# A change to a kernel

A Trainium2 kernel in Tile for eight cores. Each change is traced through the code before it is run; then its result is given, and at the end why.

## The inputs

From the reference program:

~~~python
kernel_name = 'mk_seq_preln_d1_jaxref_r8_046dd5'
~~~

The reference program's inputs, by name, type and shape, before any split over the cores:

~~~text
L0_attn_hidden_states: bfloat16 [8, 512, 256]
L0_attn_q_w: bfloat16 [2048, 256]
L0_attn_q_b: bfloat16 [2048]
L0_attn_k_w: bfloat16 [2048, 256]
L0_attn_k_b: bfloat16 [2048]
L0_attn_v_w: bfloat16 [2048, 256]
L0_attn_v_b: bfloat16 [2048]
L0_attn_a_w: bfloat16 [16, 256]
L0_attn_a_b: bfloat16 [16]
L0_attn_b_w: bfloat16 [16, 256]
L0_attn_b_b: bfloat16 [16]
L0_attn_og_w: bfloat16 [2048, 256]
L0_attn_o_w: bfloat16 [256, 2048]
L0_attn_o_b: bfloat16 [256]
L0_ffn_w_fc: bfloat16 [640, 256]
L0_ffn_w_proj: bfloat16 [256, 640]
~~~

## The kernel

This version passes the check below.

~~~python
import concourse.bass as bass
import concourse.tile as tile
from concourse import mybir
from concourse.masks import make_identity
F32 = mybir.dt.float32
BF16 = mybir.dt.bfloat16
AF = mybir.ActivationFunctionType
ALU = mybir.AluOpType
NH, D, H, L = 16, 128, 256, 512
NT = L // 128
HF = 640
NF = HF // 128
BLOCKS = [(0, 1), (2,), (3,)]
NB = len(BLOCKS)
LN_EPS = 1e-5
NORM_EPS2 = float(D) * 1e-24
def input_shard_spec():
    return {"L0_attn_hidden_states": (("core_a", "core_b", "hbm"), None, None)}
def kernel(tc, ins, outs):
    nc = tc.nc
    x_d = ins["L0_attn_hidden_states"][0]
    out_d = outs[0]
    import contextlib
    with contextlib.ExitStack() as es:
        cst = es.enter_context(tc.sbuf_pool(name="cst", bufs=1))
        wk = es.enter_context(tc.sbuf_pool(name="wk", bufs=4))
        ps = es.enter_context(tc.psum_pool(name="ps", bufs=4))
        dr = es.enter_context(tc.tile_pool(name="dr", bufs=1, space=bass.MemoryType.DRAM))
        def mm(shape, dtype=F32, name="mm"):
            return ps.tile(shape, dtype, tag="mm", name=name)
        def opb(c, shape, name="op"):
            return ps.tile(shape, F32, tag=f"op{c}", name=name, bufs=1)
        ET = mybir.EngineType
        es.enter_context(tc.manual_schedule(engines={ET.PE, ET.Activation, ET.DVE, ET.Pool, ET.SP}))
        xt = cst.tile([128, NT, H], BF16, name="xt")
        xv = x_d.rearrange("(t p) f -> p t f", p=128)
        nc.sync.dma_start(out=xt[:, 0:2, :], in_=xv[:, 0:2, :])
        nc.scalar.dma_start(out=xt[:, 2:4, :], in_=xv[:, 2:4, :])
        qkb_row = cst.tile([32, D], BF16, name="qkb_row")
        nc.scalar.dma_start(out=qkb_row[0:16, :], in_=ins["L0_attn_q_b"][:].rearrange("(h d) -> h d", d=D))
        nc.scalar.dma_start(out=qkb_row[16:32, :], in_=ins["L0_attn_k_b"][:].rearrange("(h d) -> h d", d=D))
        wT = {}
        for nm in ("q", "k", "v", "og"):
            wT[nm] = cst.tile([128, 2, NH * D], BF16, name=f"w{nm}T")
        bwT = cst.tile([128, 2, NH], BF16, name="bwT")
        owT = cst.tile([128, NH, H], BF16, name="owT")
        fcT = cst.tile([128, 2, HF], BF16, name="fcT")
        pjT = cst.tile([128, NF, H], BF16, name="pjT")
        vb = cst.tile([128, NH * D], BF16, name="vb")
        ob = cst.tile([128, H], BF16, name="ob")
        bb = cst.tile([128, NH], BF16, name="bb")
        def wload(nm, g):
            sl = slice(g * 512, (g + 1) * 512)
            nc.sync.dma_start_transpose(out=wT[nm][:, :, sl], in_=ins[f"L0_attn_{nm}_w"][sl, :])
        def owload(g):
            nc.sync.dma_start_transpose(out=owT[:, g * 4:(g + 1) * 4, :],
                                        in_=ins["L0_attn_o_w"][:, g * 512:(g + 1) * 512])
        def wrest(nm):
            dst, src = {"fc": (fcT, "L0_ffn_w_fc"), "pj": (pjT, "L0_ffn_w_proj"),
                        "bw": (bwT, "L0_attn_b_w")}[nm]
            nc.sync.dma_start_transpose(out=dst[:], in_=ins[src][:, :])
        wload("q", 0)
        wload("k", 0)
        wrest("bw")
        nc.sync.dma_start(out=bb[:], in_=ins["L0_attn_b_b"][:].partition_broadcast(128))
        for g in range(1, 4):
            wload("q", g)
            wload("k", g)
        wload("v", 0)
        wload("og", 0)
        nc.sync.dma_start(out=vb[:], in_=ins["L0_attn_v_b"][:].partition_broadcast(128))
        nc.sync.dma_start(out=ob[:], in_=ins["L0_attn_o_b"][:].partition_broadcast(128))
        wrest("fc")
        wrest("pj")
        wload("og", 1)
        wload("v", 1)
        owload(0)
        owload(1)
        late = [lambda: (wload("og", 2), wload("v", 2), owload(2)),
                lambda: (wload("og", 3), wload("v", 3), owload(3)), lambda: None, lambda: None]
        wz = cst.tile([128, 512], BF16, name="wz")
        nc.vector.memset(wz[:], 0.0)
        eps_t = cst.tile([128, 1], F32, name="eps_t")
        nc.vector.memset(eps_t[:], LN_EPS)
        ones_c = cst.tile([128, 1], BF16, name="ones_c")
        nc.vector.memset(ones_c[:], 1.0)
        ones_f = cst.tile([128, 128], F32, name="ones_f")
        nc.gpsimd.memset(ones_f[:], 1.0)
        ptz = [cst.tile([128, 8, 128], BF16, name=f"pt{i}") for i in range(2)]
        for one in ptz:
            nc.gpsimd.memset(one[:], 0.0)
        dummy = cst.tile([128, 1], F32, name="dummy")
        nc.scalar.activation(dummy[:], eps_t[:], AF.Sqrt)
        ident = cst.tile([128, 128], BF16, name="ident")
        make_identity(nc, ident[:])
        mask = cst.tile([128, 64], BF16, name="mask")
        nc.gpsimd.memset(mask[:], 1.0)
        for c in range(2):
            half = mask[c * 64:(c + 1) * 64, :]
            nc.gpsimd.affine_select(out=half, in_=half, compare_op=ALU.is_ge, fill=0.0, base=0,
                                    pattern=[[1, 64]], channel_multiplier=-1)
        def warm(n, cols=512):
            wps = mm([128, 512], name="warm")
            for _ in range(n):
                nc.tensor.matmul(wps[:, 0:cols], lhsT=wz[:, 0:128], rhs=wz[:, 0:cols], start=True, stop=True)
        warm(10)
        I32 = mybir.dt.int32
        def rsqrt_steps(eng, w, y, n, nm):
            ti = wk.tile([128, n], I32, name=f"nt{nm}", bufs=2)
            a = wk.tile([128, n], F32, name=f"na{nm}", bufs=2)
            eng.tensor_scalar(ti[:], w.bitcast(I32), 1, None, ALU.arith_shift_right)
            yield
            eng.tensor_scalar(y.bitcast(I32), ti[:], -1.0, 1597463007.0, ALU.mult, ALU.add)
            yield
            for _ in range(2):
                eng.tensor_tensor(a[:], y, y, ALU.mult)
                yield
                eng.scalar_tensor_tensor(a[:], a[:], -0.5, w, ALU.mult, ALU.mult)
                yield
                eng.scalar_tensor_tensor(y, a[:], 1.5, y, ALU.add, ALU.mult)
                yield
        def normalize(eng, dst, src, mean, rs):
            if eng == "act":
                nb = wk.tile([128, 1], F32, name="nb")
                nc.vector.scalar_tensor_tensor(nb[:], mean, -1.0, rs, ALU.mult, ALU.mult)
                nc.scalar.activation(dst, src, AF.Identity, scale=rs, bias=nb[:])
            else:
                eng.tensor_scalar(dst, src, mean, rs, ALU.subtract, ALU.mult)
        hsT = cst.tile([128, 2, L], BF16, name="hsT")
        mv1 = cst.tile([128, NT, 2], F32, name="mv1")
        rs1 = cst.tile([128, NT], F32, name="rs1")
        st1 = wk.tile([128, NT, 6], F32, name="st1", bufs=1)
        def stats(*ts):
            for t in ts:
                nc.vector.bn_stats(out=st1[:, t, :], in_=xt[:, t, :])
        def aggr(*ts):
            for t in ts:
                nc.vector.bn_aggr(out=mv1[:, t, :], in_=st1[:, t, :])
        def std(half):
            hl = slice(2 * half, 2 * half + 2)
            nc.scalar.activation(rs1[:, hl], mv1[:, hl, 1], AF.Sqrt, bias=eps_t[:])
        def rstd(half):
            hl = slice(2 * half, 2 * half + 2)
            nc.vector.reciprocal(rs1[:, hl], rs1[:, hl])
        def norm_T(t, copy):
            hs = wk.tile([128, H], BF16, name="hs1")
            normalize(nc.vector, hs[:], xt[:, t, :], mv1[:, t, 0:1], rs1[:, t:t + 1])
            tp = mm([128, 2, 128], BF16, name="tp1")
            for kb in range(2):
                nc.tensor.transpose(tp[:, kb, :], hs[:, kb * 128:(kb + 1) * 128], ident[:])
            copy(hsT[:, :, t * 128:(t + 1) * 128], tp[:])
        stats(0, 1)
        aggr(0, 1)
        std(0)
        stats(2, 3)
        rstd(0)
        aggr(2, 3)
        std(1)
        norm_T(0, nc.scalar.copy)
        warm(1, 256)
        norm_T(1, nc.scalar.copy)
        rstd(1)
        warm(1, 256)
        norm_T(2, nc.scalar.copy)
        norm_T(3, nc.vector.tensor_copy)
        bps = opb(0, [128, 512], name="bps")[:].bitcast(BF16)[:, 0:32]
        nc.tensor.transpose(bps, qkb_row[:], ident[0:32, 0:32])
        qkb = cst.tile([128, 32], F32, name="qkb")
        nc.vector.tensor_copy(qkb[:], bps)
        side = []
        def pull(n, big=False):
            for _ in range(n):
                ready = [one for one in side if one[1] == 0 or (big and one[1] < 0)]
                for one in side:
                    if one[1] > 0:
                        one[1] -= 1
                for one in sorted(ready, key=lambda one: (one[2], one[3] == turn[0])):
                    try:
                        if one[1] < 0:
                            big = False
                        one[1] = next(one[0]) or 0
                        turn[0] += 1
                        one[3] = turn[0]
                        break
                    except StopIteration:
                        side.remove(one)
        turn = [1]
        def add(gen, rank=1):
            side.append([gen, 0, rank, 0])
        qT = cst.tile([128, NH, L], BF16, name="qT")
        kT = cst.tile([128, NH, L], BF16, name="kT")
        ssq = {}
        rn = cst.tile([128, 4, 2, 4, NT], F32, name="rn")
        rqd = dr.tile([64, 128], BF16, name="rqd")
        rqbc = cst.tile([128, NH, L], BF16, name="rqbc")
        sqs = {}
        K_ON_DVE = (0, 1, 2, 3, 5, 8, 11, 14)
        Q_SQ_DVE = (4, 7, 9, 12, 14, 15)
        def qk_proj(h):
            pp = []
            for j in range(2):
                p = (opb(j, [128, L], name="qk") if h % 3 == 2 else mm([128, L], name="qk"))[:]
                pp.append(p)
            w = L // 2 if h == 0 else L
            for c in range(0, L, w):
                for j, nm in enumerate("qk"):
                    for kb in range(2):
                        nc.tensor.matmul(pp[j][:, c:c + w], lhsT=wT[nm][:, kb, h * D:(h + 1) * D],
                                         rhs=hsT[:, kb, c:c + w], start=kb == 0, stop=kb == 1,
                                         skip_group_check=True)
            for j, dst in enumerate((qT, kT)):
                p = pp[j]
                bias = qkb[:, j * 16 + h:j * 16 + h + 1]
                if j == 1 and h in K_ON_DVE:
                    nc.vector.tensor_scalar(dst[:, h, :], p, bias, None, ALU.add)
                    pull(1)
                else:
                    nc.scalar.activation(dst[:, h, :], p, AF.Identity, bias=bias)
        xob = cst.tile([128, NT, H], BF16, name="xob")
        def qk_sq(h):
            for j in (1, 0):
                dst = (qT, kT)[j]
                sq = wk.tile([128, L], BF16, name=f"sq{j}")
                eng = nc.gpsimd if j == 0 and h not in Q_SQ_DVE else nc.vector
                eng.tensor_tensor(sq[:], dst[:, h, :], dst[:, h, :], ALU.mult)
                if eng is nc.vector:
                    pull(1)
                sqs[h, j] = sq
        def qk_sums(h):
            if h % 4 == 0:
                ssq[h // 4] = ps.tile([128, 2, 4, NT], F32, name="ssq", tag="y", bufs=2)
            for j in (1, 0):
                sq = sqs.pop((h, j))
                for t in range(NT):
                    nc.tensor.matmul(ssq[h // 4][:, j, h % 4, t:t + 1], lhsT=sq[:, t * 128:(t + 1) * 128],
                                     rhs=ones_c[:], start=True, stop=True)
        bz = cst.tile([128, NT, NH], F32, name="bz")
        beta = cst.tile([128, NH, NT], F32, name="beta")
        rkb = cst.tile([128, NH, NT], F32, name="rkb")
        def norm_begin(g):
            w = wk.tile([128, 32], F32, name="nw", bufs=2)
            nc.vector.tensor_scalar(w[:], ssq[g][:].rearrange("p a h t -> p (a h t)"), NORM_EPS2, None,
                                    ALU.max)
            return w
        def norm_steps(g, w):
            y = rn[:, g, :, :, :].rearrange("p a h t -> p (a h t)")
            yield from rsqrt_steps(nc.vector, w[:], y, 32, "n")
            rqb = wk.tile([128, 16], BF16, name="rqb", bufs=2)
            nc.vector.tensor_copy(rqb[:], rn[:, g, 0, :, :].rearrange("p h t -> p (h t)"))
            nc.vector.tensor_tensor(rkb[:, g * 4:(g + 1) * 4, :], rn[:, g, 1, :, :],
                                    beta[:, g * 4:(g + 1) * 4, :], ALU.mult)
            yield 6
            rqp = mm([16, 128], BF16, name="rqp")
            nc.tensor.transpose(rqp[:], rqb[:], ident[:])
            yield 2
            rqs = wk.tile([16, 128], BF16, name="rqs", bufs=2)
            nc.vector.tensor_copy(rqs[:], rqp[:])
            nc.sync.dma_start(out=rqd[g * 16:(g + 1) * 16, :], in_=rqs[:])
            src = rqd[g * 16:(g + 1) * 16, :].rearrange("a b -> (a b)")
            nc.sync.dma_start(out=rqbc[:, g * 4:(g + 1) * 4, :].rearrange("p h l -> p (h l)"),
                              in_=src.partition_broadcast(128))
            late.pop(0)()
            yield
        def beta_logits():
            bp = mm([128, NT, NH], name="bp")
            for t in range(NT):
                for kb in range(2):
                    nc.tensor.matmul(bp[:, t, :], lhsT=hsT[:, kb, t * 128:(t + 1) * 128], rhs=bwT[:, kb, :],
                                     start=kb == 0, stop=kb == 1)
            nc.vector.tensor_tensor(bz[:], bp[:], bb[:].unsqueeze(1).to_broadcast([128, NT, NH]), ALU.add)
        def betas():
            nc.scalar.activation(beta[:].rearrange("p h t -> p t h"), bz[:], AF.Softplus)
        tern = {}
        fsc = cst.tile([128, 1], F32, name="fsc")
        def tern_steps(w, nm, nap):
            wf = w[:].rearrange("p a b -> p (a b)")
            n = wf.shape[1]
            C = n // 5
            lo = cst.tile([128, n], BF16, name=f"lo{nm}")
            I16 = mybir.dt.int16
            nc.vector.tensor_scalar(lo[:].bitcast(I16), wf.bitcast(I16), 0x7FFF, None, ALU.bitwise_and)
            yield nap
            p = mm([128, 1], name=f"abp{nm}")
            for c in range(n // 128):
                nc.tensor.matmul(p[:], lhsT=lo[:, c * 128:(c + 1) * 128], rhs=ones_c[:], start=c == 0,
                                 stop=c == n // 128 - 1)
            yield 1
            s = cst.tile([128, 1], F32, name=f"abs{nm}")
            nc.vector.tensor_copy(s[:], p[:])
            yield nap
            p = mm([128, 1], name=f"abt{nm}")
            nc.tensor.matmul(p[:], lhsT=ones_f[:], rhs=s[:], start=True, stop=True)
            yield 1
            m = cst.tile([128, 1], F32, name=f"mean{nm}")
            nc.vector.tensor_scalar(m[:], p[:], 1.0 / (n * 128), 1e-5, ALU.mult, ALU.max)
            yield
            th = cst.tile([128, 2], F32, name=f"th{nm}")
            nc.vector.tensor_scalar(th[:, 0:1], m[:], 0.7, None, ALU.mult)
            nc.vector.tensor_scalar(th[:, 1:2], m[:], -0.7, None, ALU.mult)
            yield -1
            nc.vector.tensor_scalar(lo[:], wf, th[:, 1:2], None, ALU.is_lt)
            yield -1
            nc.vector.tensor_scalar(wf, wf, th[:, 0:1], None, ALU.is_gt)
            yield
            for c in range(5):
                cs = slice(c * C, (c + 1) * C)
                nc.gpsimd.tensor_tensor(wf[:, cs], wf[:, cs], lo[:, cs], ALU.subtract)
                yield
            tern[nm] = m
        def tern_all():
            yield from tern_steps(fcT, "fc", 3)
            yield from tern_steps(pjT, "pj", 6)
            nc.vector.tensor_tensor(fsc[:], tern["fc"][:], tern["fc"][:], ALU.mult)
            nc.vector.tensor_tensor(fsc[:], fsc[:], tern["pj"][:], ALU.mult)
            yield
        x1 = cst.tile([128, NT, H], F32, name="x1")
        fin = cst.tile([128, NT, H], BF16, name="fin")
        hs2T = cst.tile([128, 2, L], BF16, name="hs2T")
        items = []
        for b, tl in enumerate(BLOCKS):
            n = 8 // len(tl)
            items += [(b, list(range(h, h + n)), tl) for h in range(0, NH, n)]
        nj = len(items)
        vs, scs, pts, grs, ops, gos, ys = {}, {}, {}, {}, {}, {}, {}
        def v_piece(J, i):
            b, hl, tl = items[J]
            t = tl[i % len(tl)]
            h0 = hl[0] if len(tl) == 2 else hl[4 * i]
            p = opb(i, [128, 512], name="v")
            for kb in range(2):
                nc.tensor.matmul(p[:], lhsT=hsT[:, kb, t * 128:(t + 1) * 128],
                                 rhs=wT["v"][:, kb, h0 * D:h0 * D + 512], start=kb == 0, stop=kb == 1)
            v = wk.tile([128, 512], BF16, name="v_sb", bufs=4)
            nc.vector.tensor_tensor(v[:], p[:], vb[:, h0 * D:h0 * D + 512], ALU.add)
            for hh in range(4):
                vs[J, h0 + hh, t] = v[:, hh * D:(hh + 1) * D]
        def pairs(J):
            b, hl, tl = items[J]
            return [(h, t) for h in hl for t in tl]
        def stage_s(J):
            sp = mm([128, 8, 64], name="S")
            for n, (h, t) in enumerate(pairs(J)):
                for c in range(2):
                    tk = slice(t * 128 + c * 64, t * 128 + c * 64 + 64)
                    nc.tensor.matmul(sp[c * 64:(c + 1) * 64, n, :], lhsT=kT[:, h, tk], rhs=qT[:, h, tk],
                                     start=True, stop=True, skip_group_check=True)
            scs[J] = sp, wk.tile([128, 8, 64], BF16, name="sc", bufs=2)
        def stage_sc(J, pr):
            sp, sc = scs[J]
            for n, (h, t) in list(enumerate(pairs(J)))[pr * 4:pr * 4 + 4]:
                nc.scalar.activation(sc[:, n, :], sp[:, n, :], AF.Copy, scale=rkb[:, h, t:t + 1])
        def stage_pt(J):
            sc = scs.pop(J)[1]
            for c in range(2):
                cs = slice(c * 64, (c + 1) * 64)
                eng = nc.vector
                eng.tensor_tensor(ptz[J % 2][cs, :, cs], sc[cs, :, :],
                                  mask[cs, :].unsqueeze(1).to_broadcast([64, 8, 64]), ALU.mult)
        def stage_pv(J):
            op = [opb(c, [128, 4, 128]) for c in range(2)]
            for n, (h, t) in enumerate(pairs(J)):
                nc.tensor.matmul(op[n // 4][:, n % 4, :], lhsT=vs[J, h, t], rhs=ptz[J % 2][:, n, :], start=True,
                                 stop=True)
            ops[J] = op
        def stage_og(J, pr):
            b, hl, tl = items[J]
            hl = hl[pr * len(hl) // 2:(pr + 1) * len(hl) // 2]
            tok = slice(tl[0] * 128, (tl[-1] + 1) * 128)
            N = len(tl) * 128
            p = mm([128, len(hl), N], name="og")
            for n, h in enumerate(hl):
                for kb in range(2):
                    nc.tensor.matmul(p[:, n, :], lhsT=wT["og"][:, kb, h * D:(h + 1) * D], rhs=hsT[:, kb, tok],
                                     start=kb == 0, stop=kb == 1)
            gs = wk.tile([128, len(hl), N], BF16, name=f"gs{len(tl)}", bufs=3)
            nc.scalar.activation(gs[:], p[:], AF.Silu)
            if pr == 0:
                grs[J] = wk.tile([128, 8, 128], BF16, name="gr", bufs=3)
            gr = grs[J][:, pr * 4:pr * 4 + 4, :].rearrange("p n i -> p (n i)")
            nc.gpsimd.tensor_tensor(gr.rearrange("p (h l) -> p h l", l=N), gs[:], rqbc[:, hl[0]:hl[-1] + 1, tok],
                                    ALU.mult)
        def stage_go(J, half):
            if half == 0:
                gos[J] = wk.tile([128, 8, 128], BF16, name="go", bufs=2)
            sl = slice(half * 4, half * 4 + 4)
            nc.vector.tensor_tensor(gos[J][:, sl, :], ops[J][half][:], grs[J][:, sl, :], ALU.mult)
        def stage_y(J, half):
            b, hl, tl = items[J]
            go = gos[J]
            if b not in ys:
                ys[b] = ps.tile([128, len(tl), H], F32, name="y", tag="y", bufs=2)
                for i, t in enumerate(tl):
                    nc.tensor.matmul(ys[b][:, i, :], lhsT=ident[:], rhs=xob[:, t, :], start=i == 0, stop=False,
                                     skip_group_check=True)
            for n, (h, t) in list(enumerate(pairs(J)))[half * 4:half * 4 + 4]:
                nc.tensor.matmul(ys[b][:, tl.index(t), :], lhsT=go[:, n, :],
                                 rhs=owT[:, h, :], start=False, stop=h == NH - 1, skip_group_check=True)
        every = [cst.tile([128, nt, 8, H], BF16, name=f"every{b}")
                 for b, nt in enumerate(map(len, BLOCKS))]
        def send(b, i):
            t = BLOCKS[b][i]
            parts = [(0, 128, t)] if b < NB - 1 else [(32 * k, 32 * k + 32, t + k) for k in range(4)]
            for lo, hi, s in parts:
                cc.remote_dma_broadcast_einops(every[b][lo:hi, i, :, :], fin[lo:hi, t, :], remote_sem=cc.sems[s],
                                               repeat="R p f -> S p R f")
            for lo, hi, s in parts:
                cc.wait_inc(cc.sems[s], 16, acquire=[every[b][lo:hi, i, :, :]])
                nc.sync.dma_start(out=out_d[:, t * 128 + lo:t * 128 + hi, :].rearrange("r p f -> p r f"),
                                  in_=every[b][lo:hi, i, :, :])
        ff = {}
        def ffn_ln(b, i):
            nt = len(BLOCKS[b])
            if i == 0:
                ff[b] = dict(mv=wk.tile([128, nt, 2], F32, name="mv2", bufs=2), hs={}, tp={},
                             sc=wk.tile([128, nt], F32, name="sc2", bufs=2),
                             f=wk.tile([128, NF, nt * 128], BF16, name=f"f{nt}", bufs=1), steps=ffn_sc(b))
            st = wk.tile([128, 6], F32, name="st2", bufs=2)
            nc.vector.bn_stats(out=st[:], in_=ys[b][:, i, :])
            nc.vector.bn_aggr(out=ff[b]["mv"][:, i, :], in_=st[:])
        def ffn_hs(b, i, eng):
            hs = wk.tile([128, H], BF16, name="hs2")
            mean = ff[b]["mv"][:, i, 0:1]
            if eng == "act":
                nb = wk.tile([128, 1], F32, name="nb")
                nc.vector.tensor_scalar(nb[:], mean, -1.0, None, ALU.mult)
                nc.scalar.activation(hs[:], ys[b][:, i, :], AF.Identity, bias=nb[:])
            else:
                eng.tensor_scalar(hs[:], ys[b][:, i, :], mean, None, ALU.subtract)
            ff[b]["hs"][i] = hs
        def ffn_sc(b):
            sc = ff[b]["sc"][:]
            nc.vector.tensor_scalar(sc, ff[b]["mv"][:, :, 1], LN_EPS, None, ALU.add)
            yield
            nc.vector.reciprocal(sc, sc)
            yield
            nc.vector.tensor_scalar(sc, sc, fsc[:], None, ALU.mult)
            while True:
                yield
        def ffn_tp(b, i):
            tp = mm([128, 2, 128], BF16, name="tp2")
            for kb in range(2):
                nc.tensor.transpose(tp[:, kb, :], ff[b]["hs"][i][:, kb * 128:(kb + 1) * 128], ident[:])
            ff[b]["tp"][i] = tp
        def ffn_tc(b, i, copy):
            t = BLOCKS[b][i]
            copy(hs2T[:, :, t * 128:(t + 1) * 128], ff[b]["tp"][i][:])
        def ffn_x1(b, i):
            nc.scalar.copy(x1[:, BLOCKS[b][i], :], ys[b][:, i, :])
        def ffn_fc(b, *cs, on_pool=(), relu_dve=()):
            N = len(BLOCKS[b]) * 128
            c0 = BLOCKS[b][0] * 128
            rs = []
            for c in cs:
                fp = mm([128, N], name="fc")
                for kb in range(2):
                    nc.tensor.matmul(fp[:], lhsT=fcT[:, kb, c * 128:(c + 1) * 128],
                                     rhs=hs2T[:, kb, c0:c0 + N], start=kb == 0, stop=kb == 1)
                r = wk.tile([128, N], BF16, name=f"r{N}", bufs=5)
                if c in relu_dve:
                    nc.vector.tensor_scalar(r[:], fp[:], 0.0, None, ALU.max)
                else:
                    nc.scalar.activation(r[:], fp[:], AF.Relu)
                if relu_dve:
                    rs.append((c, r))
                    continue
                eng = nc.gpsimd if c in on_pool else nc.vector
                eng.tensor_tensor(ff[b]["f"][:, c, :], r[:], r[:], ALU.mult)
                if eng is nc.vector:
                    next(ff[b]["steps"])
            for c, r in rs:
                nc.vector.tensor_tensor(ff[b]["f"][:, c, :], r[:], r[:], ALU.mult)
        def ffn_pj(b, i):
            t = BLOCKS[b][i]
            pp = mm([128, H], name="pj")
            for c in range(NF):
                nc.tensor.matmul(pp[:], lhsT=ff[b]["f"][:, c, i * 128:(i + 1) * 128], rhs=pjT[:, c, :],
                                 start=c == 0, stop=c == NF - 1)
            nc.vector.scalar_tensor_tensor(fin[:, t, :], pp[:], ff[b]["sc"][:, i:i + 1], x1[:, t, :], ALU.mult, ALU.add)
            send(b, i)
        DV, AC = nc.vector.tensor_copy, nc.scalar.copy
        plan = {
            (4, 0): lambda: (ffn_ln(0, 0), ffn_ln(0, 1), ffn_hs(0, 0, "act"), ffn_hs(0, 1, "act")),
            (4, 6): lambda: (ffn_tp(0, 0), ffn_tp(0, 1), ffn_tc(0, 0, DV)),
            (4, 8): lambda: (ffn_tc(0, 1, AC), ffn_x1(0, 0), ffn_x1(0, 1)),
            (4, 7): lambda: ffn_fc(0, 0),
            (5, 1): lambda: ffn_fc(0, 1),
            (5, 2): lambda: ffn_fc(0, 2),
            (5, 3): lambda: ffn_fc(0, 3),
            (5, 4): lambda: ffn_fc(0, 4),
            (5, 0): lambda: pull(20) or pull(20, big=True) or pull(20, big=True) or pull(20),
            (5, 7): lambda: ffn_pj(0, 0),
            (6, 1): lambda: (ffn_ln(1, 0), ffn_hs(1, 0, "act"), next(ff[1]["steps"]), ffn_pj(0, 1)),
            (6, 4): lambda: next(ff[1]["steps"]),
            (6, 6): lambda: (ffn_tp(1, 0), ffn_tc(1, 0, AC), ffn_x1(1, 0)),
            (6, 8): lambda: ffn_fc(1, 0, 1, 2, on_pool=(0, 2)),
            (6, 7): lambda: ffn_fc(1, 3, 4),
            (7, 1): lambda: ffn_pj(1, 0),
        }
        for h in range(NH + 2):
            if h == NH + 1:
                stage_og(1, 1)
            if h < NH:
                qk_proj(h)
            if 1 <= h <= NH:
                qk_sq(h - 1)
            if h >= 2:
                qk_sums(h - 2)
                if (h - 2) % 4 == 3:
                    add(norm_steps((h - 2) // 4, norm_begin((h - 2) // 4)), 0)
            if h == 2:
                beta_logits()
            if h == 4:
                betas()
            if h == 8:
                nc.scalar.activation(dummy[:], eps_t[:], AF.Silu)
                add(tern_all())
            if 8 <= h < 8 + NT:
                nc.gpsimd.tensor_tensor(xob[:, h - 8, :], xt[:, h - 8, :], ob[:], ALU.add)
            if h == NH - 4:
                v_piece(0, 0)
            if h == NH - 3:
                v_piece(0, 1)
            if h == NH - 2:
                stage_og(0, 0)
            if h == NH - 1:
                stage_s(0)
                stage_sc(0, 0)
                stage_sc(0, 1)
                stage_og(0, 1)
            if h == NH:
                stage_pt(0)
                stage_og(1, 0)
            pull(2, big=True)
        for J in range(nj):
            b = items[J][0]
            more = J + 1 < nj
            ahead = J + 2 < nj
            def slot(k, n):
                plan.get((J, k), lambda: None)()
                pull(n, big=k == 1)
            if more:
                stage_s(J + 1)
                stage_sc(J + 1, 0)
            slot(0, 0)
            stage_pv(J)
            stage_go(J, 0)
            stage_go(J, 1)
            slot(1, 5)
            if ahead:
                stage_og(J + 2, 0)
            if more:
                stage_sc(J + 1, 1)
            slot(2, 0)
            if ahead:
                stage_og(J + 2, 1)
            slot(3, 1)
            if more:
                v_piece(J + 1, 0)
                slot(4, 0)
                stage_pt(J + 1)
                slot(5, 3)
                stage_y(J, 0)
                slot(6, 0)
                v_piece(J + 1, 1)
                slot(8, 3)
            else:
                stage_y(J, 0)
            stage_y(J, 1)
            slot(7, 3)
            if J == 3:
                assert not late and "fc" in tern
                cc = es.enter_context(tc.collective(replica_groups=[list(range(8))],
                                                    shared_outs=[e[:] for e in every], sems=NT + 3))
        b = NB - 1
        ffn_ln(b, 0)
        ffn_hs(b, 0, nc.vector)
        ffn_x1(b, 0)
        warm(2)
        for kb, copy in enumerate((DV, AC)):
            tp = mm([128, 128], BF16, name="tp3")
            nc.tensor.transpose(tp[:], ff[b]["hs"][0][:, kb * 128:(kb + 1) * 128], ident[:])
            copy(hs2T[:, kb, L - 128:], tp[:])
        for _ in range(3):
            next(ff[b]["steps"])
        ffn_fc(b, *range(NF), relu_dve=(1,))
        ffn_pj(b, 0)
~~~

## The check

Each version is built for the chip and then run in the instruction-level simulator with its race detector on. The run must end, and the outputs must be finite and agree with the reference within bounds. A version can fail by a data race, a semaphore race, a deadlock, NaN or inf, wrong values, a read of memory that it has not written, or a refusal by the build. The simulator fills memory that was never written with NaN and refuses most reads of bytes that still belong to an earlier tile. Tile gives a tile its slot at its first write; tiles of one tag take their slots in the order in which the code first writes them, while other ready work may be reordered; a deadlock over slots is found when the kernel is built. The race detector takes semaphore waits and drains, with what follows from them, as order. Queue order serves between TensorE's matmuls and transposes, except in the row-tile case below; on another engine it does not order a compute instruction's write after an earlier compute instruction's read, whatever the distance. It also counts as data races, when nothing orders them, two engines on one PSUM bank and 32-partition quadrant, reads included; two matmuls from different row tiles of one tiling mode into one bank and quadrant; and two Pool instructions in which different Q7 cores both read or both write the same 16 partitions, the cores being counted from each operand's start partition. A wait on an engine's compute instruction covers its earlier compute instructions. Most reads of SBUF or PSUM bytes last written under another tensor's name are refused, padding included.

## Change 1, to the kernel above

~~~diff
--- before.py
+++ after.py
@@ -491,9 +491,8 @@
             (5, 7): lambda: ffn_pj(0, 0),
             (6, 1): lambda: (ffn_ln(1, 0), ffn_hs(1, 0, "act"), next(ff[1]["steps"]), ffn_pj(0, 1)),
             (6, 4): lambda: next(ff[1]["steps"]),
-            (6, 6): lambda: (ffn_tp(1, 0), ffn_tc(1, 0, AC), ffn_x1(1, 0)),
-            (6, 8): lambda: ffn_fc(1, 0, 1, 2, on_pool=(0, 2)),
-            (6, 7): lambda: ffn_fc(1, 3, 4),
+            (6, 8): lambda: (ffn_tp(1, 0), ffn_tc(1, 0, AC), ffn_x1(1, 0)),
+            (6, 7): lambda: ffn_fc(1, *range(NF), on_pool=(0, 2)),
             (7, 1): lambda: ffn_pj(1, 0),
         }
         for h in range(NH + 2):
@@ -503,10 +502,12 @@
                 qk_proj(h)
             if 1 <= h <= NH:
                 qk_sq(h - 1)
-            if h >= 2:
-                qk_sums(h - 2)
-                if (h - 2) % 4 == 3:
-                    add(norm_steps((h - 2) // 4, norm_begin((h - 2) // 4)), 0)
+            for hh in {2: (), 14: (11, 12)}.get(h, (h - 3,) if h < 14 else (h - 2,)):
+                if hh < 0:
+                    continue
+                qk_sums(hh)
+                if hh % 4 == 3:
+                    add(norm_steps(hh // 4, norm_begin(hh // 4)), 0)
             if h == 2:
                 beta_logits()
             if h == 4:
~~~

### Trace

1. The diff, hunk by hunk.
 - Hunk 1, `plan`: `ffn_tp/ffn_tc/ffn_x1` of block 1 move from `(6, 6)` to `(6, 8)`. All five `ffn_fc` chunks of block 1 go to `(6, 7)`. Touched: tag `mm`, `hs2T`, `x1`, `ys[1]`, tags `r128` and `f128`.
 - Hunk 2, main loop: `qk_sums(h - 2)` becomes a list over `hh`. Touched: `sqs`, tag `y` (`ssq`), and the moments at which `norm_begin` and `add(norm_steps(...), 0)` run, hence `rn`, `rkb`, `rqd`, `rqbc` and `late`.

2. Hunk 1, data order. Slot 8 comes after `v_piece(J + 1, 1)` and before `stage_y(J, 1)`; slot 7 comes after it. `ffn_tp(1, 0)` reads the `hs` written at `(6, 1)`. `ffn_tc` writes `hs2T` in slot 8, and `ffn_fc` reads it in slot 7. `ffn_pj(1, 0)` at `(7, 1)` reads `f` afterwards.
 The Pool squares stay SBUF only: `r` and `f`, chunks 0 and 2. `r128` has 5 buffers for 5 chunks, and `f128` has one tile per block.

3. Hunk 1, the `steps` generator. `next` is called at `(6, 1)`, at `(6, 4)` and for the vector chunks 1, 3, 4. Before the change the vector chunks were also 1, 3, 4. The scale is complete by the third `next`, before `ffn_pj(1, 0)`. Closed.

4. Hunk 2, indices. h=0 and h=1 give -3 and -2, skipped; h=2 gives nothing; h=3 gives 0; h=6 gives 3; h=10 gives 7; h=13 gives 10; h=14 gives 11 and 12; h=15 gives 13; h=16 gives 14; h=17 gives 15. Every head occurs once, in order. `qk_sq(12)` runs at h=13, before `qk_sums(12)`.
 Tags `sq0` and `sq1` have 4 buffers. At iteration h the heads h-3, h-2, h-1 are alive, so three are in use. At h=14 heads 11, 12, 13 are alive. Closed. `ssq[3]` is first written after `norm_begin(2)`, and `y` has two slots.

5. `norm_steps` for groups 0, 1, 2 and 3 is now added at h=6, 10, 14, 17; before it was h=5, 9, 13, 17. The generator emits its instructions only when pulled. Does each group's `rqbc` write still come before the reads in `stage_og`?
 Count of `next` calls: `rsqrt_steps` gives 8 yields. Call 9 writes `rkb` and ends at `yield 6`. Call 10 is the transpose and ends at `yield 2`. Call 11 writes `rqbc`.
 A value n makes the entry ready n+1 pulls later, because `ready` is built before the decrement. So call 10 is 7 pulls after call 9, and call 11 is 3 pulls after call 10. Rank 0 goes ahead of `tern_all`. Between two norm entries, the key `one[3] == turn[0]` puts the one that ran last behind.

6. Pulls after the change, numbered from the end of h=6.
 - h=6: 1-2. h=7: 3-5. h=8: 6-10. h=9: 11-13.
 - h=10: 14-15 in `qk_sq(9)`, then group 1 is added, 16-17.
 - h=11: 18-21. h=12: 22-24. h=13: 25-28.
 - h=14: 29-30, group 2 is added, 31-32.
 - h=15: 33-36. h=16: 37-40. h=17: group 3 is added, 41-42.
 - J=0: `slot(0, 0)` has none, `slot(1, 5)` has 43-47.

7. Group 0: call 9 at pull 9, call 10 at 16, call 11 at 19 (h=11). `stage_og(0, 0)` reads heads 0 and 1 at h=14. Closed.
 Group 1: calls at 17, 18, 20, 21, 22, 23, 24, 25, 26. Call 9 is at 26, call 10 at 33, call 11 at 36, the last pull of h=15. `stage_og(1, 0)` is at h=16. Closed, though by one iteration only.

8. Group 2: calls 1 and 2 at pulls 31 and 32. Pull 33 goes to group 1's call 10; 34 and 35 to group 2; 36 to group 1's call 11. Then 37, 38, 39, 40 are calls 5 to 8.
 At 41 group 3 is present and group 2 ran last, so group 3 takes it. Group 2's call 9 is at 42, call 10 at 49, and call 11 at 52.
 The `rkb` write at 42 precedes `stage_sc(2, 0)` at J=1. The `rqbc` write does not fare so well: after `slot(1, 5)`, which ends at pull 47, the code runs `stage_og(J + 2, 0)` with J=0.

9. What does that call read? `items[2]` is block 0, heads 8-11, tiles (0, 1). For pr=0 `hl` is heads 8 and 9, so the read is `rqbc[:, 8:10, 0:256]` in `nc.gpsimd.tensor_tensor(... rqbc[:, hl[0]:hl[-1] + 1, tok], ALU.mult)`.
 The only writer of those bytes is `nc.sync.dma_start(out=rqbc[:, g * 4:(g + 1) * 4, :]...)` with g=2. Its call comes at pull 52, in J=0's `slot(8, 3)` (48 in slot 3, 49-51 in slot 5, 52-54 in slot 8). There is no memset of `rqbc`. `stage_og(2, 1)` after `slot(2, 0)`, also before pull 48, reads heads 10 and 11 in the same state.
 Tile builds dependencies from the order of the code, so a writer emitted later is ordered after the reader; it cannot supply the data.

10. Is the count sound? The same method on the passing code, numbering from the end of h=5: group 2 starts at 30, call 9 is at 40, call 10 at 47, call 11 at 50. `slot(1, 5)` there covers 46-50, so the write lands on exactly the last pull before the read. The later `add` uses up that margin: in the old numbering the new call 11 is at 55. The count agrees with the passing code.

11. Slot pressure in `mm`. `tern_steps` allocates its `abpfc` tile at pull 14 and is ready at 16, but rank 0 takes every pull to 26, so the tile is read only at 27 (end of h=13). Does this starve the tag?
 Meanwhile `rqp` is used between 16 and 19, and `qk_proj(12)` and `qk_proj(13)` take two tiles each, read in the same call; `qk_proj(11)` uses `opb`. At most three of four slots are alive, and slots come from a free pool, so no cycle follows from these lines.

12. Weights for that `stage_og`: `wload("og", 2)` is issued in `late[0]`, run at pull 19. So the `rqbc` operand alone is missing.

13. Weighing. The read of `rqbc` heads 8-11 before any write is fixed by the trace order and holds on every schedule. `rqbc` is in a pool with `bufs=1`, under its own name, so those bytes are unwritten NaN fill. NaN would then travel through `gr`, `go` and `ys[0]` as a consequence, with the unwritten read met first. The `mm` residency is only a lesser risk. Forecast: failure by a read of never-written memory.

Verdict before the run: it reads memory that it has not written, or goes out of bounds (chance of passing: 4 in 100).

### Result

The version read memory that it had not written, or went out of bounds.

~~~text
concourse.bass_interp.WorkerFailure: Worker process crashed during simulation: 1 (exit code 1), 2 (exit code 1), 3 (exit code 1), 4 (exit code 1), 5 (exit code 1), 6 (exit code 1), 7 (exit code 1), 8 (exit code 1)
Worker 1 raised RuntimeError: Attempt to read data for sbuf tensor rqbc_230 (id: 40) accessed memory that's uninitialized
(The other workers' errors are in this exception's `raised`, and on stderr.)
~~~

## Trying a fix

Step 9 found it: the message's `rqbc_230` is `rqbc`, read by the Pool multiply of `stage_og(2, 0)` before group 2's broadcast exists. The entry `14: (11, 12)` sets it off by adding that group at h=14; a repair can add it at h=13.

~~~diff
--- before.py
+++ after.py
@@ -503,5 +503,5 @@
             if 1 <= h <= NH:
                 qk_sq(h - 1)
-            for hh in {2: (), 14: (11, 12)}.get(h, (h - 3,) if h < 14 else (h - 2,)):
+            for hh in {2: (), 13: (10, 11)}.get(h, (h - 3,) if h < 14 else (h - 2,)):
                 if hh < 0:
                     continue
~~~

Group 2 joins after pull 26; its calls 9, 10 and 11 fall at 37, 44 and 47, so `rqbc` is written on the last pull before `stage_og(2, 0)`. Group 1 stays at 36 and group 3 ends at 61, inside J=1's first five pulls. Head 11's squares exist from h=12. The risk is `abpfc`, now holding one of four `mm` slots from 14 to 38; at most three tiles seem alive beside a new one, so passing is likely. Chance of passing: 88 in 100.

The patched version passed the check.

The pass confirms that the earlier add cures the fault. An add at h=12 would not do, though head 11's squares exist by then: from pull 23 group 2 would alternate with group 1, whose call 11 would move from 36 to 40, after `stage_og(1, 0)` has read its heads. Head 11's sums give up the added lag of one iteration. There is still no pull to spare, and hunk 1 passed only together with the rest. The patched version was not run on a chip.

## Why change 1 failed

Tile takes dependencies from source order: a writer emitted after a reader waits for that reader and cannot supply its data. Before the change group 2 was added at h=13, ahead of group 3, and its write fell on the last pull before the read.

A chip would be harmed: `gr` would multiply by stale SBUF contents, giving wrong outputs (not run).

The trace in hindsight. The forecast was right, and by the real cause. Steps 8 and 9 decided it, and both hold. The recount agrees with step 6's pull numbers, step 7's groups 0 and 1, and step 10's old numbering.

Steps 1 and 2 misname a tag: no `f128` exists. The tile is `name=f"f{nt}"`, so block 1 uses `f1`, whose single buffer block 2 shares; the failure does not turn on it.

The result also closes the slot doubt of step 11, which checks only the interval around the first `abpfc` tile: a deadlock over slots is found when the kernel is built, and this version did build. In the patched version that tile is held longer, to pull 38, and that version built and passed too.

To carry over. When a change shifts where a pull-driven generator is added, recount its pulls, with its sleeps and its rivals of equal rank, up to the call that writes, and compare that with the source position of the first reader.
